# A change to a kernel

A Trainium2 kernel in raw Bass. Each change is traced through the code before it is run; then its result is given, and at the end why.

## The inputs

From the reference program:

~~~python
kernel_name = 'mk_seq_postln_d1_jaxref_r8_22b81a'
_drawn_inputs = setup_inputs
def setup_inputs(seed: int=0):
    np.random.seed(seed)
    _w = jnp.asarray
    def _L0_attn_setup():
        import jax, jax.numpy as jnp
        import numpy as np
        DIM = 512
        N_HEADS = 32
        N_KV_HEADS = 8
        HEAD_DIM = DIM // N_HEADS
        N_REP = N_HEADS // N_KV_HEADS
        ROPE_BASE = 500000.0
        B, S = (2, 256)
        def _rope_cos_sin(seq_len, head_dim):
            inv_freq = 1.0 / ROPE_BASE ** (jnp.arange(0, head_dim, 2, dtype=jnp.float32) / head_dim)
            t = jnp.arange(seq_len, dtype=jnp.float32)
            freqs = jnp.outer(t, inv_freq)
            return (jnp.cos(freqs), jnp.sin(freqs))
        def _apply_rope(x, cos, sin):
            half = x.shape[-1] // 2
            x1, x2 = (x[..., :half], x[..., half:])
            return jnp.concatenate([x1 * cos - x2 * sin, x2 * cos + x1 * sin], axis=-1)
        key = jax.random.key(seed)
        k1, k2, k3 = jax.random.split(key, 3)
        x = jax.random.normal(k1, (B, S, DIM), dtype=jnp.float32)
        qkv_out = (N_HEADS + 2 * N_KV_HEADS) * HEAD_DIM
        w_qkv = jax.random.normal(k2, (qkv_out, DIM), dtype=jnp.float32) * DIM ** (-0.5)
        w_o = jax.random.normal(k3, (DIM, DIM), dtype=jnp.float32) * DIM ** (-0.5)
        return {'x': x, 'w_qkv': w_qkv, 'w_o': w_o}
    _L0_attn_in = _L0_attn_setup()
    def _L0_ffn_setup():
        import jax, jax.numpy as jnp
        import numpy as np
        B, S, D, O, E, R = (4, 256, 512, 512, 8, 16)
        SCALING = 32.0 / 16.0
        MAX_THRESHOLD = 0.125
        key = jax.random.key(seed)
        ks = jax.random.split(key, 8)
        return {'x': jax.random.normal(ks[0], (B, S, D), jnp.float32), 'W_base': jax.random.normal(ks[1], (O, D), jnp.float32) * (1.0 / np.sqrt(D)), 'b_base': jax.random.normal(ks[2], (O,), jnp.float32) * 0.02, 'W_gate': jax.random.normal(ks[3], (E, D), jnp.float32) * (1.0 / np.sqrt(D)), 'W_thr': jax.random.normal(ks[4], (D,), jnp.float32) * (1.0 / np.sqrt(D)), 'b_thr': jax.random.normal(ks[5], (1,), jnp.float32) * 0.02, 'A_w': jax.random.normal(ks[6], (E, R, D), jnp.float32) * (1.0 / np.sqrt(D)), 'B_w': jax.random.normal(ks[7], (E, O, R), jnp.float32) * (1.0 / np.sqrt(R))}
    _L0_ffn_in = _L0_ffn_setup()
    _d = {'L0_attn_x': _L0_attn_in['x'], 'L0_attn_w_qkv': _L0_attn_in['w_qkv'], 'L0_attn_w_o': _L0_attn_in['w_o'], 'L0_ffn_W_base': _L0_ffn_in['W_base'], 'L0_ffn_b_base': _L0_ffn_in['b_base'], 'L0_ffn_W_gate': _L0_ffn_in['W_gate'], 'L0_ffn_W_thr': _L0_ffn_in['W_thr'], 'L0_ffn_b_thr': _L0_ffn_in['b_thr'], 'L0_ffn_A_w': _L0_ffn_in['A_w'], 'L0_ffn_B_w': _L0_ffn_in['B_w']}
    _x0 = _d['L0_attn_x']
    _d['L0_attn_x'] = jax.random.normal(jax.random.fold_in(jax.random.key(seed), 1), (4, 256, 512), dtype=_x0.dtype)
    del _x0
    return _d
def setup_inputs(seed=0):
    import zlib
    import numpy as np
    out = dict(_drawn_inputs(seed))
    spreads = {}
    factors = {'L0_ffn_b_base': 5.53}
    for name, (base, spread) in spreads.items():
        noise = np.random.default_rng([zlib.crc32(name.encode()), seed]).standard_normal(out[name].shape)
        drawn = base * np.exp(spread * noise) if base else spread * noise
        out[name] = jnp.asarray(drawn.astype(out[name].dtype))
    for name, factor in factors.items():
        out[name] = (out[name] * factor).astype(out[name].dtype)
    return out
~~~

## The kernel

This version passes the check below. Parts that the changes do not touch are left out, as marked.

~~~python
from contextlib import ExitStack
import math
import concourse.bass as bass
from concourse import mybir
F32 = mybir.dt.float32
F32R = mybir.dt.float32r
BF16 = mybir.dt.bfloat16
F16 = mybir.dt.float16
ALU = mybir.AluOpType
ACT = mybir.ActivationFunctionType
AX = mybir.AxisListType
P = 128
B, S, D = 4, 256, 512
NT = S // P
KC = D // P
G, R, DH = 8, 4, 16
H = G * R
QK = (R + 1) * P
QKV = QK + G * DH
E, LR = 8, 16
AG = E * LR + E + 2
EPS = 1e-5
SCALING = 2.0
MAX_THRESHOLD = 0.125
SCALE = 1.0 / math.sqrt(DH)
LIFT = math.log(1024.0) / SCALE
Q_PARTS = (0, 1, 0, 1, 2, 0)
K_PARTS = (0, 0, 1, 1, 0, 2)
ROWS = 16 * len(Q_PARTS)
VC = 3 * DH + 1
UNITS = B * G
# ... lines 32 to 39 stand in the diff
        def sb(name, shape, dt):
            return ctx.enter_context(nc.sbuf_tensor(name, shape, dt))
        def sem(name):
            return ctx.enter_context(nc.semaphore(name))
        raw = sb("raw", [P, 3, QKV], F32)
        wq_hi, wq_lo = (sb(n, [P, KC, QKV], F32R) for n in ("wq_hi", "wq_lo"))
        wo_hi, wo_lo = (sb(n, [P, KC, D], F32R) for n in ("wo_hi", "wo_lo"))
        wb_hi, wb_lo = (sb(n, [P, KC, D], F32R) for n in ("wb_hi", "wb_lo"))
        ag_hi, ag_lo = (sb(n, [P, KC, AG], F32R) for n in ("ag_hi", "ag_lo"))
        bw_hi, bw_lo = (sb(n, [P, D], F32R) for n in ("bw_hi", "bw_lo"))
        xT_raw = sb("xT_raw", [P, KC, S], F32)
        xT_hi, xT_lo = (sb(n, [P, KC, S], F32R) for n in ("xT_hi", "xT_lo"))
# ... lines 52 to 57 left out
        k_aug = [sb(f"k_aug{i}", [ROWS + 2, G, S], BF16) for i in range(2)]
        v_aug = sb("v_aug", [P, V_RING, NT, G, VC], BF16)
        v_rest = sb("v_rest", [P, NT, G, DH], F32)
        neg_max = sb("neg_max", [P, 2, NT, 4 * R], F32)
        m_part = [sb(f"m_part{i}", [NT * 4 * R, P], BF16) for i in range(2)]
        prob = sb("prob", [P, 2, PCOLS], F32)
# ... lines 64 to 67 left out
        attn = sb("attn", [P, NT, D], F32)
        aT_hi, aT_lo = (sb(n, [P, NT, KC, P], F32R) for n in ("aT_hi", "aT_lo"))
        s_buf = sb("s_buf", [P, NT, D], F32)
        y_buf = sb("y_buf", [P, NT, D], F32)
        stats = sb("stats", [P, NT, 6], F32)
# ... lines 73 to 78 stand in the diff
        gate_c = sb("gate_c", [P, 2, NT], F32)
        gate_r = sb("gate_r", [P, 2, NT], F32)
        gate_t = sb("gate_t", [P, NT], F32)
        gate_w = sb("gate_w", [P, NT, E], F32)
        w_sum = sb("w_sum", [P, NT], F32)
        w_inv = sb("w_inv", [P, NT], F32)
        h_w = sb("h_w", [P, NT, E * LR], F32)
        hT_hi, hT_lo = (sb(n, [P, NT, P], F32R) for n in ("hT_hi", "hT_lo"))
        ident = sb("ident", [P, P], F32)
        ident_b = sb("ident_b", [P, P], BF16)
        mask_b = sb("mask_b", [P, P], BF16)
        b_row = sb("b_row", [P, D], F32)
        b_thr = sb("b_thr", [P, 1], F32)
        tables = sb("tables", [P, 2, S], F32)
        half = sb("half", [P, NT], F32)
        score = [ctx.enter_context(nc.psum_tensor(f"score{i}", [P, 512], F32)) for i in range(2)]
        st_a = ctx.enter_context(nc.psum_tensor("st_a", [P, 1024], F32))
# ... lines 96 to 102 stand in the diff
        raw_lo = sem("raw_lo")
        xT_in, x_in, small_in = sem("xT_in"), sem("x_in"), sem("small_in")
        xT_hi_done, xT_lo_done = sem("xT_hi_done"), sem("xT_lo_done")
        consts, ones = sem("consts"), sem("ones")
        acc_full, acc_free = sem("acc_full"), sem("acc_free")
        turn_full, turn_free = sem("turn_full"), sem("turn_free")
# ... lines 109 to 113 left out
        score_full, score_free = sem("score_full"), sem("score_free")
        st_full, exp_done, masked, p1_done = sem("st_full"), sem("exp_done"), sem("masked"), sem("p1_done")
        p2_dve, p2_pool = sem("p2_dve"), sem("p2_pool")
        pv_done, o_evac, o_scaled = sem("pv_done"), sem("o_evac"), sem("o_scaled")
        turn_hi = sem("turn_hi")
        stat_done, rstd_done, ln_done, yb_done = sem("stat_done"), sem("rstd_done"), sem("ln_done"), sem("yb_done")
# ... lines 120 to 152 stand in the diff
        chunks += [(ag, KC * AG, ag_hi[:, :, :].rearrange("p k n -> p (k n)"),
                    ag_lo[:, :, :].rearrange("p k n -> p (k n)"), 1.0)]
        chunks += [(bw, D, bw_hi[:, :], bw_lo[:, :], SCALING)]
        chunk_step = {n: 1 + (n - KC) for n in range(KC, len(chunks))}
        block = ctx.enter_context(nc.Block())
        @block.sync
        def _(sp):
# ... lines 160 to 180 left out
            def fill_max(b, half_):
                n = 2 * b + half_
                sp.wait_ge(turn_free, nth(("max", b, half_), TURN) + 1)
                for c in range(2):
                    for t in range(NT):
                        sp.dma_start(q_aug[b % 2][ROWS + c:ROWS + c + 1, 4 * R * half_:4 * R * (half_ + 1), t * P:(t + 1) * P],
                                     m_part[c][t * 4 * R:(t + 1) * 4 * R, :]).then_inc(max_in[n % 2], 16)
            load_xT(0)
            for n in range(3):
                load_chunk(n)
            sp.dma_start(tables[:, :, :], tab).then_inc(small_in, 16)
            sp.dma_start(b_row[:, :], bbase).then_inc(small_in, 16)
# ... lines 193 to 204 stand in the diff
                            sp.wait_ge(acc_free, nth(("wo", b - 1, 1), ACC) + 1)
                        sp.dma_start(x_tok[:, :, :], x[b]).then_inc(x_in, 16)
                for kind, b, t in tasks(j):
                    if kind == "split":
# ... lines 209 to 217 left out
        def _(pe):
            def take(task, kinds, full, free):
                n = nth(task, kinds)
                if n:
                    pe.wait_ge(free, n)
            def three(dst, a_hi, a_lo, b_hi, b_lo, first, last):
# ... lines 224 to 286 stand in the diff
                pe.wait_ge(p1_done, u + 1)
                pe.wait_ge(p2_dve, u + 1)
                pe.wait_ge(p2_pool, u + 1)
# ... lines 290 to 296 left out
                for t in range(NT):
                    for r in range(R):
                        dst = o_view[:, R * t + r, :]
                        at = [(r * S + t * P, 0)] + ([(R * S + r * P, 1)] if t else [])
                        for c, kb in at:
                            for pp in (p1, p2):
                                last = pe.matmul(dst, pp[:, i, c:c + P], v[kb], start=(kb == 0 and pp is p1),
                                                 stop=((c, kb) == at[-1] and pp is p2))
                last.then_inc(pv_done, 1)
# ... lines 306 to 362 stand in the diff
            def high(n):
                act.wait_ge(raw_in[n % 3], 16 * (n // 3 + 1))
                _, cols, hi, _, scale = chunks[n]
                act.activation(hi, raw[:, n % 3, 0:cols], ACT.Copy, scale=scale).then_inc(raw_hi, 1)
# ... lines 367 to 371 left out
            def qkv(b, i):
                act.wait_ge(acc_full, nth(("qkv", b, i), ACC) + 1)
                n = 3 * b + i
                if n:
                    act.wait_ge(rope_done, n)
                w = 2 * S if i < 2 else S
                act.activation(swapped[0:64, 0:w], acc[64:128, 0:w], ACT.Copy).then_inc(swap_done, 1)
                act.activation(swapped[64:128, 0:w], acc[0:64, 0:w], ACT.Copy).then_inc(swap_done, 1)
                if i == 2:
                    if b >= V_RING:
                        act.wait_ge(pv_done, G * (b - V_RING + 1))
                    v = v_aug[:, b % V_RING, :, :, :]
                    src = acc[:, S:2 * S].rearrange("p (t g d) -> p t g d", t=NT, g=G)
# ... lines 385 to 399 stand in the diff
                if u >= 2:
                    act.wait_ge(pv_done, u - 1)
                act.activation(p1[:, i, :], prob[:, i, :], ACT.Copy).then_inc(p1_done, 1)
            def turned(task):
                kind, b, t = task
                act.wait_ge(turn_full, nth(task, TURN) + 1)
                if kind == "attnT" and b:
# ... lines 407 to 425 stand in the diff
                    act.wait_ge(consts, 4)
                for t in range(NT):
                    act.activation(gate_e[:, t, :], h_raw[:, t, E * LR:E * LR + E], ACT.Exp, bias=neg_top[:, t:t + 1],
                                   accum_out=gate_c[:, 0, t:t + 1]).then_inc(gate_act, 1)
                act.activation(gate_c[:, 1, :], h_raw[:, :, AG - 2], ACT.Exp, scale=-1.0,
                               bias=b_thr[:, 0:1]).then_inc(gate_act, 1)
# ... lines 432 to 436 left out
            def split_second(b):
                act.wait_ge(rest_done, b + 1)
                act.activation(part[1][:, :, :], qk[:, :, :], ACT.Copy).then_inc(part_done, 1)
            x_high(0)
            for n in range(KC):
                high(n)
            for i in range(3):
# ... lines 444 to 459 stand in the diff
                    if kind == "qkv":
                        qkv(b, t)
# ... lines 462 to 471 stand in the diff
                        gate(b)
        @block.vector
        def _(dve):
            links = [0]
            def link(ins):
                links[0] += 1
                ins.then_inc(dve_chain, 1)
                dve.wait_ge(dve_chain, links[0])
# ... lines 480 to 488 left out
            def qkv(b, i):
# ... lines 490 to 502 left out
                if i == 2:
                    ins = dve.tensor_tensor(v_rest[:, :, :, :],
                                            acc[:, S:2 * S].rearrange("p (t g d) -> p t g d", t=NT, g=G),
                                            v_aug[:, b % V_RING, :, :, 0:DH], ALU.subtract)
                    ins.then_inc(v_step, 1)
# ... lines 508 to 531 stand in the diff
            def second_part(u):
                i = u % 2
                dve.wait_ge(p1_done, u + 1)
                c = slice(0, R * S)
                dve.tensor_tensor(p2[:, i, c], prob[:, i, c], p1[:, i, c], ALU.subtract).then_inc(p2_dve, 1)
            def gather(u):
                i = u % 2
                dve.wait_ge(pv_done, u + 1)
                if u >= 2:
                    dve.wait_ge(o_scaled, u - 1)
                dve.tensor_reduce(o_sum[:, i, :, :], o_view[:, :, 0:3 * DH].rearrange("p n (c d) -> p n d c", c=3),
                                  AX.X, ALU.add).then_inc(o_evac, 1)
                dve.reciprocal(o_inv[:, i, :], o_view[:, :, 3 * DH]).then_inc(o_evac, 1)
            def turned(task):
# ... lines 546 to 555 stand in the diff
                dve.wait_ge(acc_full, nth(task, ACC) + 1)
                if kind == "wo":
                    dve.wait_ge(x_in, 16 * (b + 1))
# ... lines 559 to 561 left out
                else:
                    dve.wait_ge(yb_done, NT * b + t + 1)
                    res, dst = s_buf[:, t, :], y_buf[:, t, :]
                dve.tensor_tensor(dst, acc[:, :], res, ALU.add).then_inc(acc_free, 1)
# ... lines 566 to 591 stand in the diff
                if b:
                    dve.wait_ge(turn_full, nth(("hT", b - 1, NT - 1), TURN) + 1)
                for t in range(NT):
                    ins = dve.tensor_tensor(h_w[:, t, :].rearrange("p (e r) -> p e r", e=E),
# ... lines 596 to 638 stand in the diff
            def link(ins):
                links[0] += 1
                ins.then_inc(pool_chain, 1)
                pool.wait_ge(pool_chain, links[0])
# ... lines 643 to 653 left out
            def qkv(b, i):
                n = 3 * b + i
                tiles = 2 if i < 2 else 1
                w = tiles * S
                pool.wait_ge(swap_done, 2 * n + 2)
                sin = tables[:, 1:2, :].broadcast_to([P, tiles, S])
                swap = swapped[:, 0:w].rearrange("p (i t) -> p i t", i=tiles)
                link(pool.tensor_tensor(swap, swap, sin, ALU.mult))
                pool.wait_ge(acc_free, nth(("qkv", b, i), ACC) + 1)
                if b and i == 0:
                    pool.wait_ge(part_done, 3 * b)
                pool.tensor_tensor(qk[:, 2 * i:2 * i + tiles, :].rearrange("p i t -> p (i t)"), roped_cos[:, 0:w],
                                   swapped[:, 0:w], ALU.add).then_inc(rope_done, 1)
                if i == 2:
                    pool.wait_ge(v_step, 4 * b + 3)
                    pool.tensor_tensor(v_aug[:, b % V_RING, :, :, 2 * DH:3 * DH], v_rest[:, :, :, :],
                                       v_aug[:, b % V_RING, :, :, DH:2 * DH], ALU.subtract).then_inc(v_step, 1)
# ... lines 671 to 688 left out
            def scale(u):
                b, g = divmod(u, G)
                i = u % 2
                pool.wait_ge(o_evac, 2 * u + 2)
                if b and g == 0:
                    pool.wait_ge(turn_full, nth(("attnT", b - 1, NT - 1), TURN) + 1)
                dst = attn[:, :, g * R * DH:(g + 1) * R * DH].rearrange("p t (r d) -> p t r d", r=R)
                src = o_sum[:, i, :, :].rearrange("p (t r) d -> p t r d", t=NT)
                inv = o_inv[:, i, :].rearrange("p (t r) -> p t r", t=NT).unsqueeze(3).broadcast_to([P, NT, R, DH])
                pool.tensor_tensor(dst, src, inv, ALU.mult).then_inc(o_scaled, 1)
# ... lines 699 to 710 stand in the diff
                    mask(j - LAG_ST)
                for task in tasks(j):
                    kind, b, t = task
                    if kind == "qkv":
# ... lines 715 to 717 left out
                    if kind == "wo":
                        inverse_deviation(4 * b + t, t)
                    if kind == "ffn":
                        inverse_deviation(4 * b + 2 + t, t)
# ... lines 722 to 729 stand in the diff
    import concourse.bacc as bacc
    from concourse.bass_utils import run_bass_kernel_spmd
    x = np.asarray(L0_attn_x)
    half_, freq, group = np.meshgrid(np.arange(2), np.arange(DH // 2), np.arange(G), indexing="ij")
# ... lines 734 to 769 left out
~~~

## The check

Each version is built for the chip and then run in the instruction-level simulator with its race detector on. The run must end, and the outputs must be finite and agree with the reference within bounds. A version can fail by a data race, a semaphore race, a deadlock, NaN or inf, wrong values, a read of memory that it has not written, or a refusal by the build. The simulator fills memory that was never written with NaN and refuses most reads of bytes that still belong to an earlier tile.

## Change 1, to the kernel above

~~~diff
--- before.py
+++ after.py
@@ -32,8 +32,8 @@
 PCOLS = R * S + R * P
 MASKED = -1e37
 V_RING = 3
-LAG_ST, LAG_SPLIT, LAG_PV = 6, 7, 8
-STEPS = UNITS + 2 * G
+LAG_ST, LAG_SPLIT, LAG_PV, LAG_GATHER = 6, 7, 8, 9
+STEPS = UNITS + 2 * G + 1
 def build(nc, xT, x, wqkv, wo, wb, ag, bw, bbase, bthr, tab, out):
     ctx = ExitStack()
     with ctx:
@@ -73,6 +73,7 @@
         mean_var = sb("mean_var", [P, NT, 2], F32)
         var_eps = sb("var_eps", [P, NT], F32)
         rstd = sb("rstd", [P, NT], F32)
+        shift = sb("shift", [P, NT], F32)
         h_raw = sb("h_raw", [P, NT, AG], F32)
         neg_top = sb("neg_top", [P, NT], F32)
         gate_e = sb("gate_e", [P, NT, E], F32)
@@ -96,7 +97,7 @@
         st_b = ctx.enter_context(nc.psum_tensor("st_b", [P, 512], F32))
         o_ps = ctx.enter_context(nc.psum_tensor("o_ps", [P, 512], F32))
         acc = ctx.enter_context(nc.psum_tensor("acc", [P, 512], F32))
-        turn = ctx.enter_context(nc.psum_tensor("turn", [P, 512], F32))
+        turn_ps = ctx.enter_context(nc.psum_tensor("turn", [P, 512], F32))
         o_view = o_ps[:, 0:NT * R * VC].rearrange("p (n c) -> p n c", c=VC)
         raw_in = [sem(f"raw_in{i}") for i in range(3)]
         raw_hi = sem("raw_hi")
@@ -120,33 +121,39 @@
         gate_act, gate_dve, hw_done = sem("gate_act"), sem("gate_dve"), sem("hw_done")
         dve_chain, pool_chain = sem("dve_chain"), sem("pool_chain")
         stored = [sem(f"stored{i}") for i in range(NT)]
+        ACC, TURN = ("qkv", "wo", "adapt", "ffn"), ("max", "attnT", "yT", "hT")
         def tasks(j):
             todo = []
             if j % 4 == 0 and 0 < j <= UNITS:
                 todo.append(("max", (j - 1) // G, (j // 4 - 1) % 2))
             for b in range(B):
                 first = G * (b - 1)
-                if b and j in (first + 2, first + 3, first + 4):
-                    todo.append(("qkv", b, j - first - 2))
-                if b and j == first + 5:
-                    todo.append(("split", b, 0))
+                if b:
+                    todo += {
+                        first: [("qkv", b, 0)],
+                        first + 3: [("qkv", b, 1)],
+                        first + 5: [("qkv", b, 2)],
+                        first + 6: [("split", b, 0)],
+                    }.get(j, [])
                 t0 = G * b + 16
                 todo += {
                     t0: [("attnT", b, 0), ("attnT", b, 1)],
                     t0 + 1: [("wo", b, 0)],
                     t0 + 2: [("norm1", b, 0), ("wo", b, 1)],
                     t0 + 3: [("norm1", b, 1), ("yT", b, 0), ("yT", b, 1)],
-                    t0 + 4: [("adapt", b, 0), ("adapt", b, 1)],
-                    t0 + 5: [("gate", b, 0), ("hT", b, 0), ("hT", b, 1)],
-                    t0 + 6: [("ffn", b, 0)],
-                    t0 + 7: [("norm2", b, 0), ("ffn", b, 1), ("norm2", b, 1)],
+                    t0 + 4: [("adapt", b, 0)],
+                    t0 + 5: [("gate", b, 0)],
+                    t0 + 6: [("hT", b, 0), ("hT", b, 1), ("ffn", b, 0)],
+                    t0 + 7: [("norm2", b, 0), ("ffn", b, 1)],
+                    t0 + 8: [("norm2", b, 1)],
                 }.get(j, [])
             return todo
+        def turns(j):
+            return [t for t in tasks(j) if t[0] in TURN]
         prologue = [("qkv", 0, 0), ("qkv", 0, 1), ("qkv", 0, 2), ("split", 0, 0)]
-        order = prologue + [t for j in range(STEPS + 8) for t in tasks(j)]
+        order = prologue + [t for j in range(STEPS) for t in tasks(j)]
         def nth(task, kinds):
             return sum(t[0] in kinds for t in order[:order.index(task)])
-        ACC, TURN = ("qkv", "wo", "adapt", "ffn"), ("max", "attnT", "yT", "hT")
         chunks = [(wqkv[:, k, :], QKV, wq_hi[:, k, :], wq_lo[:, k, :], 1.0) for k in range(KC)]
         chunks += [(wo[:, k, :], D, wo_hi[:, k, :], wo_lo[:, k, :], 1.0) for k in range(KC)]
         chunks += [(wb[:, k, :], D, wb_hi[:, k, :], wb_lo[:, k, :], 1.0) for k in range(KC)]
@@ -193,12 +200,12 @@
             sp.dma_start(b_thr[:, :], bthr).then_inc(small_in, 16)
             load_chunk(3)
             fill_aug(0)
-            for j in range(STEPS + 8):
+            for j in range(STEPS):
                 for n in chunk_step:
                     if chunk_step[n] == j + 1:
                         load_chunk(n)
                 for b in range(B):
-                    if j == G * (b - 1) and b:
+                    if b and j == max(G * (b - 1) - 3, 0):
                         load_xT(b)
                     if j == G * b + 14:
                         if b:
@@ -224,63 +231,88 @@
                 pe.matmul(dst, a_hi, b_hi, start=first, stop=False)
                 pe.matmul(dst, a_hi, b_lo, start=False, stop=False)
                 return pe.matmul(dst, a_lo, b_hi, start=False, stop=last)
-            def qkv(b, i):
-                take(("qkv", b, i), ACC, acc_full, acc_free)
-                pe.wait_ge(xT_hi_done, b + 1)
-                pe.wait_ge(xT_lo_done, b + 1)
-                for tile in ((2 * i, 2 * i + 1) if i < 2 else (R,)):
-                    dst = acc[:, (tile % 2) * S:(tile % 2 + 1) * S] if i < 2 else acc[:, 0:S]
-                    for k in range(KC):
-                        if b == 0 and i == 0 and tile == 0:
-                            pe.wait_ge(raw_hi, k + 1)
-                            pe.wait_ge(raw_lo, k + 1)
-                        c = slice(tile * P, (tile + 1) * P)
-                        last = three(dst, wq_hi[:, k, c], wq_lo[:, k, c], xT_hi[:, k, :], xT_lo[:, k, :],
-                                     k == 0, k == KC - 1)
-                if i == 2:
-                    for t in range(NT):
+            def dense_quarter(task, q):
+                kind, b, t = task
+                if q == 0:
+                    take(task, ACC, acc_full, acc_free)
+                if kind == "qkv":
+                    if q == 0 and t == 0:
+                        pe.wait_ge(xT_hi_done, b + 1)
+                        pe.wait_ge(xT_lo_done, b + 1)
+                    if t < 2:
+                        tile, ks, dst = 2 * t + q // 2, (2 * (q % 2), 2 * (q % 2) + 1), acc[:, (q // 2) * S:(q // 2 + 1) * S]
+                    elif q < 2:
+                        tile, ks, dst = R, (2 * q, 2 * q + 1), acc[:, 0:S]
+                    if t < 2 or q < 2:
+                        for k in ks:
+                            if b == 0 and t == 0 and q < 2:
+                                pe.wait_ge(raw_hi, k + 1)
+                                pe.wait_ge(raw_lo, k + 1)
+                            c = slice(tile * P, (tile + 1) * P)
+                            last = three(dst, wq_hi[:, k, c], wq_lo[:, k, c], xT_hi[:, k, :], xT_lo[:, k, :],
+                                         k == 0, k == KC - 1)
+                    else:
                         for k in range(KC):
-                            c = slice(t * P, (t + 1) * P)
-                            last = three(acc[:, S + t * P:S + (t + 1) * P], xT_hi[:, k, c], xT_lo[:, k, c],
+                            c = slice((q - 2) * P, (q - 1) * P)
+                            last = three(acc[:, S + (q - 2) * P:S + (q - 1) * P], xT_hi[:, k, c], xT_lo[:, k, c],
                                          wq_hi[:, k, QK:QKV], wq_lo[:, k, QK:QKV], k == 0, k == KC - 1)
-                last.then_inc(acc_full, 1)
-            def scores(u):
+                elif kind == "adapt":
+                    tt = q // 2
+                    pe.wait_ge(turn_free, nth(("yT", b, tt), TURN) + 1)
+                    for k in (2 * (q % 2), 2 * (q % 2) + 1):
+                        if b == 0 and q == 0:
+                            pe.wait_ge(raw_lo, 3 * KC + 1)
+                        last = three(acc[:, tt * S:tt * S + AG], aT_hi[:, tt, k, :], aT_lo[:, tt, k, :],
+                                     ag_hi[:, k, :], ag_lo[:, k, :], k == 0, k == KC - 1)
+                else:
+                    if q == 0:
+                        pe.wait_ge(turn_free, nth(("attnT" if kind == "wo" else "yT", b, t), TURN) + 1)
+                        if b == 0 and t == 0:
+                            pe.wait_ge(raw_lo, 2 * KC if kind == "wo" else 3 * KC + 2)
+                    hi, lo = (wo_hi, wo_lo) if kind == "wo" else (wb_hi, wb_lo)
+                    last = three(acc[:, :], aT_hi[:, t, q, :], aT_lo[:, t, q, :], hi[:, q, :], lo[:, q, :],
+                                 q == 0, q == KC - 1 and kind == "wo")
+                    if kind == "ffn" and q == KC - 1:
+                        pe.wait_ge(turn_free, nth(("hT", b, t), TURN) + 1)
+                        last = three(acc[:, :], hT_hi[:, t, :], hT_lo[:, t, :], bw_hi[:, :], bw_lo[:, :], False, True)
+                if q == 3:
+                    last.then_inc(acc_full, 1)
+            def scores(u, n):
                 b, g = divmod(u, G)
-                if g == 0:
+                if g == 0 and n == 0:
                     pe.wait_ge(aug_in[b % 2], 16 * 12 * (b // 2 + 1))
                     if b == 0:
                         pe.wait_ge(consts, 3)
                 q, k = q_aug[b % 2], k_aug[b % 2]
-                for n, (t, heads) in enumerate(((0, (0, 1, 2, 3)), (1, (0, 1)), (1, (2, 3)))):
-                    use = 3 * u + n
-                    if use >= 2:
-                        pe.wait_ge(score_free, use - 1)
-                    width = (t + 1) * P
-                    for i, r in enumerate(heads):
-                        pe.matmul(score[use % 2][:, i * width:(i + 1) * width],
-                                  q[0:ROWS, R * g + r, t * P:(t + 1) * P], k[0:ROWS, g, 0:width],
-                                  start=True, stop=False)
-                        last = pe.matmul(score[use % 2][:, (i + 1) * width - P:(i + 1) * width],
-                                         ident_b[:, :], mask_b[:, :], start=False, stop=True)
-                    last.then_inc(score_full, 1)
-            def scores_t(u):
+                t, heads = ((0, (0, 1, 2, 3)), (1, (0, 1)), (1, (2, 3)))[n]
+                use = 3 * u + n
+                if use >= 2:
+                    pe.wait_ge(score_free, use - 1)
+                width = (t + 1) * P
+                for i, r in enumerate(heads):
+                    pe.matmul(score[use % 2][:, i * width:(i + 1) * width],
+                              q[0:ROWS, R * g + r, t * P:(t + 1) * P], k[0:ROWS, g, 0:width],
+                              start=True, stop=False)
+                    last = pe.matmul(score[use % 2][:, (i + 1) * width - P:(i + 1) * width],
+                                     ident_b[:, :], mask_b[:, :], start=False, stop=True)
+                last.then_inc(score_full, 1)
+            def scores_t(u, late):
                 b, g = divmod(u, G)
-                if g % 4 == 0:
+                if g % 4 == 0 and not late:
                     n = 2 * b + g // 4
                     pe.wait_ge(max_in[n % 2], 64 * (n // 2 + 1))
                 if u == 0:
                     pe.wait_ge(ones, 2)
                 if u:
-                    pe.wait_ge(exp_done, 2 * u - 1)
+                    pe.wait_ge(exp_done, 2 * u if late else 2 * u - 1)
                 q, k = q_aug[b % 2], k_aug[b % 2]
-                for i in range(2):
-                    last = pe.matmul(st_a[:, i * 512:(i + 1) * 512], k[:, g, 0:P],
-                                     q[:, R * g + 2 * i:R * g + 2 * i + 2, :], start=True, stop=True)
+                if late:
+                    last = pe.matmul(st_b[:, :], k[:, g, P:S], q[:, R * g:R * g + R, P:S], start=True, stop=True)
+                else:
+                    for i in range(2):
+                        last = pe.matmul(st_a[:, i * 512:(i + 1) * 512], k[:, g, 0:P],
+                                         q[:, R * g + 2 * i:R * g + 2 * i + 2, :], start=True, stop=True)
                 last.then_inc(st_full, 1)
-                if u:
-                    pe.wait_ge(exp_done, 2 * u)
-                pe.matmul(st_b[:, :], k[:, g, P:S], q[:, R * g:R * g + R, P:S],
-                          start=True, stop=True).then_inc(st_full, 1)
             def values(u):
                 b, g = divmod(u, G)
                 i = u % 2
@@ -306,57 +338,56 @@
             def max_turn(b, half_):
                 take(("max", b, half_), TURN, turn_full, turn_free)
                 pe.wait_ge(score_free, 3 * 4 * (2 * b + half_ + 1))
-                pe.transpose(turn[0:NT * 4 * R, 0:P], neg_max[:, half_, :, :].rearrange("p t h -> p (t h)"),
+                pe.transpose(turn_ps[0:NT * 4 * R, 0:P], neg_max[:, half_, :, :].rearrange("p t h -> p (t h)"),
                              ident[:, :]).then_inc(turn_full, 1)
             def turn_rows(task, src, ready, count):
                 take(task, TURN, turn_full, turn_free)
                 pe.wait_ge(ready, count)
                 for k in range(KC):
-                    last = pe.transpose(turn[:, k * P:(k + 1) * P], src[:, k * P:(k + 1) * P], ident[:, :])
+                    last = pe.transpose(turn_ps[:, k * P:(k + 1) * P], src[:, k * P:(k + 1) * P], ident[:, :])
                 last.then_inc(turn_full, 1)
-            def dense(task, hi, lo, extra=False):
-                _, b, t = task
-                take(task, ACC, acc_full, acc_free)
-                pe.wait_ge(turn_free, nth(("attnT" if task[0] == "wo" else "yT", b, t), TURN) + 1)
-                if b == 0 and t == 0:
-                    pe.wait_ge(raw_lo, {"wo": 8, "adapt": 13, "ffn": 14}[task[0]])
-                    pe.wait_ge(raw_hi, {"wo": 8, "adapt": 13, "ffn": 14}[task[0]])
-                n = hi.shape[2]
-                for k in range(KC):
-                    last = three(acc[:, 0:n], aT_hi[:, t, k, :], aT_lo[:, t, k, :], hi[:, k, :], lo[:, k, :],
-                                 k == 0, k == KC - 1 and not extra)
-                if extra:
-                    pe.wait_ge(turn_free, nth(("hT", b, t), TURN) + 1)
-                    last = three(acc[:, :], hT_hi[:, t, :], hT_lo[:, t, :], bw_hi[:, :], bw_lo[:, :], False, True)
-                last.then_inc(acc_full, 1)
+            def turn(j, n):
+                if n >= len(turns(j)):
+                    return
+                task = turns(j)[n]
+                kind, b, t = task
+                if kind == "max":
+                    max_turn(b, t)
+                if kind == "attnT":
+                    turn_rows(task, attn[:, t, :], o_scaled, G * (b + 1))
+                if kind == "yT":
+                    turn_rows(task, y_buf[:, t, :], ln_done, 4 * b + t + 1)
+                if kind == "hT":
+                    take(task, TURN, turn_full, turn_free)
+                    pe.wait_ge(hw_done, b + 1)
+                    pe.transpose(turn_ps[:, 0:P], h_w[:, t, :], ident[:, :]).then_inc(turn_full, 1)
+            def dense(j, q):
+                for task in tasks(j):
+                    if task[0] in ACC:
+                        dense_quarter(task, q)
             for i in range(3):
-                qkv(0, i)
-            for j in range(STEPS + 8):
-                if j < UNITS:
-                    scores(j)
-                if 0 <= j - LAG_ST < UNITS:
-                    scores_t(j - LAG_ST)
-                for task in tasks(j):
-                    kind, b, t = task
-                    if kind == "qkv":
-                        qkv(b, t)
-                    if kind == "max":
-                        max_turn(b, t)
-                    if kind == "attnT":
-                        turn_rows(task, attn[:, t, :], o_scaled, G * (b + 1))
-                    if kind == "yT":
-                        turn_rows(task, y_buf[:, t, :], ln_done, 4 * b + t + 1)
-                    if kind == "hT":
-                        take(task, TURN, turn_full, turn_free)
-                        pe.wait_ge(hw_done, b + 1)
-                        pe.transpose(turn[:, 0:P], h_w[:, t, :], ident[:, :]).then_inc(turn_full, 1)
-                    if kind == "wo":
-                        dense(task, wo_hi, wo_lo)
-                    if kind == "adapt":
-                        dense(task, ag_hi, ag_lo)
-                    if kind == "ffn":
-                        dense(task, wb_hi, wb_lo, extra=True)
-                if 0 <= j - LAG_PV < UNITS:
+                for q in range(4):
+                    dense_quarter(("qkv", 0, i), q)
+            for j in range(STEPS):
+                first, second, third = j < UNITS, 0 <= j - LAG_ST < UNITS, 0 <= j - LAG_PV < UNITS
+                if first:
+                    scores(j, 0)
+                dense(j, 0)
+                turn(j, 0)
+                if first:
+                    scores(j, 1)
+                dense(j, 1)
+                if second:
+                    scores_t(j - LAG_ST, False)
+                turn(j, 1)
+                dense(j, 2)
+                if first:
+                    scores(j, 2)
+                turn(j, 2)
+                dense(j, 3)
+                if second:
+                    scores_t(j - LAG_ST, True)
+                if third:
                     values(j - LAG_PV)
         @block.scalar
         def _(act):
@@ -385,15 +416,17 @@
                     act.activation(v[:, :, :, 0:DH], src, ACT.Copy).then_inc(v_step, 1)
                     act.wait_ge(v_step, 4 * b + 2)
                     act.activation(v[:, :, :, DH:2 * DH], v_rest[:, :, :, :], ACT.Copy).then_inc(v_step, 1)
-            def exps(u):
+            def exps(u, late):
                 i = u % 2
-                if u >= 2:
-                    act.wait_ge(p2_dve, u - 1)
-                    act.wait_ge(p2_pool, u - 1)
-                act.wait_ge(st_full, 2 * u + 1)
-                act.activation(prob[:, i, 0:R * S], st_a[:, :], ACT.Exp, scale=SCALE).then_inc(exp_done, 1)
-                act.wait_ge(st_full, 2 * u + 2)
-                act.activation(prob[:, i, R * S:PCOLS], st_b[:, :], ACT.Exp, scale=SCALE).then_inc(exp_done, 1)
+                if not late:
+                    if u >= 2:
+                        act.wait_ge(p2_dve, u - 1)
+                        act.wait_ge(p2_pool, u - 1)
+                    act.wait_ge(st_full, 2 * u + 1)
+                    act.activation(prob[:, i, 0:R * S], st_a[:, :], ACT.Exp, scale=SCALE).then_inc(exp_done, 1)
+                else:
+                    act.wait_ge(st_full, 2 * u + 2)
+                    act.activation(prob[:, i, R * S:PCOLS], st_b[:, :], ACT.Exp, scale=SCALE).then_inc(exp_done, 1)
             def first_part(u):
                 i = u % 2
                 act.wait_ge(masked, 2 * u + 2)
@@ -407,19 +440,31 @@
                     act.wait_ge(acc_full, nth(("ffn", b - 1, t), ACC) + 1)
                 if kind == "yT":
                     act.wait_ge(acc_full, nth(("wo", b, t), ACC) + 1)
-                act.activation(aT_hi[:, t, :, :].rearrange("p k q -> p (k q)"), turn[:, :], ACT.Copy).then_inc(turn_hi, 1)
+                act.activation(aT_hi[:, t, :, :].rearrange("p k q -> p (k q)"), turn_ps[:, :], ACT.Copy).then_inc(turn_hi, 1)
             def h_turned(task):
                 kind, b, t = task
                 act.wait_ge(turn_full, nth(task, TURN) + 1)
                 if b:
                     act.wait_ge(acc_full, nth(("ffn", b - 1, t), ACC) + 1)
-                act.activation(hT_hi[:, t, :], turn[:, 0:P], ACT.Copy).then_inc(turn_hi, 1)
+                act.activation(hT_hi[:, t, :], turn_ps[:, 0:P], ACT.Copy).then_inc(turn_hi, 1)
             def adapt(task):
                 kind, b, t = task
                 act.wait_ge(acc_full, nth(task, ACC) + 1)
                 if b:
                     act.wait_ge(hw_done, b)
-                act.activation(h_raw[:, t, :], acc[:, 0:AG], ACT.Copy).then_inc(acc_free, 1)
+                act.activation(h_raw[:, :, :], acc[:, :].rearrange("p (t n) -> p t n", t=NT)[:, :, 0:AG],
+                               ACT.Copy).then_inc(acc_free, 1)
+            def normalize(n, src, dst, t):
+                act.wait_ge(rstd_done, n + 1)
+                act.activation(dst, src, ACT.Identity, bias=shift[:, t:t + 1],
+                               scale=rstd[:, t:t + 1]).then_inc(ln_done, 1)
+            def turn(j, n):
+                if n < len(turns(j)):
+                    task = turns(j)[n]
+                    if task[0] in ("attnT", "yT"):
+                        turned(task)
+                    if task[0] == "hT":
+                        h_turned(task)
             def gate(b):
                 act.wait_ge(gate_dve, b + 1)
                 if b == 0:
@@ -444,16 +489,26 @@
                 qkv(0, i)
             split_first(0)
             split_second(0)
-            for j in range(STEPS + 8):
+            for j in range(STEPS):
+                for kind, b, t in tasks(j):
+                    if kind == "norm1":
+                        normalize(4 * b + t, s_buf[:, t, :], y_buf[:, t, :], t)
+                    if kind == "norm2":
+                        normalize(4 * b + 2 + t, y_buf[:, t, :], s_buf[:, t, :], t)
                 if 0 <= j - LAG_SPLIT < UNITS:
                     first_part(j - LAG_SPLIT)
+                turn(j, 0)
                 if 0 <= j - LAG_ST < UNITS:
-                    exps(j - LAG_ST)
+                    exps(j - LAG_ST, False)
+                turn(j, 1)
+                turn(j, 2)
+                if 0 <= j - LAG_ST < UNITS:
+                    exps(j - LAG_ST, True)
                 for n in chunk_step:
                     if chunk_step[n] == j:
                         high(n)
                 for b in range(1, B):
-                    if j == G * (b - 1) + 1:
+                    if j == G * (b - 1) - 1 or (b == 1 and j == 0):
                         x_high(b)
                 for task in tasks(j):
                     kind, b, t = task
@@ -462,10 +517,6 @@
                     if kind == "split":
                         split_first(b)
                         split_second(b)
-                    if kind in ("attnT", "yT"):
-                        turned(task)
-                    if kind == "hT":
-                        h_turned(task)
                     if kind == "adapt":
                         adapt(task)
                     if kind == "gate":
@@ -508,24 +559,24 @@
                     dve.wait_ge(v_step, 4 * b + 2)
                     ins = dve.engine_nop()
                 ins.then_inc(acc_free, 1)
-            def maxima(u):
+            def maximum(u, i):
                 b, g = divmod(u, G)
                 n = u // 4
-                if u % 4 == 0 and n >= 2:
+                if u % 4 == 0 and i == 0 and n >= 2:
                     dve.wait_ge(turn_full, nth(("max", (n - 2) // 2, n % 2), TURN) + 1)
-                for i, (t, first, heads) in enumerate(((0, 0, 4), (1, 0, 2), (1, 2, 2))):
-                    use = 3 * u + i
-                    dve.wait_ge(score_full, use + 1)
-                    at = R * (g % 4) + first
-                    dve.tensor_reduce(neg_max[:, n % 2, t, at:at + heads],
-                                      score[use % 2][:, :].rearrange("p (h k) -> p h k", h=heads), AX.X, ALU.max,
-                                      negate=True).then_inc(score_free, 1)
+                t, first, heads = ((0, 0, 4), (1, 0, 2), (1, 2, 2))[i]
+                use = 3 * u + i
+                dve.wait_ge(score_full, use + 1)
+                at = R * (g % 4) + first
+                dve.tensor_reduce(neg_max[:, n % 2, t, at:at + heads],
+                                  score[use % 2][:, :].rearrange("p (h k) -> p h k", h=heads), AX.X, ALU.max,
+                                  negate=True).then_inc(score_free, 1)
             def max_parts(b, half_):
                 n = 2 * b + half_
                 dve.wait_ge(turn_full, nth(("max", b, half_), TURN) + 1)
                 if n:
                     dve.wait_ge(max_in[(n - 1) % 2], 64 * ((n - 1) // 2 + 1))
-                src = turn[0:NT * 4 * R, 0:P]
+                src = turn_ps[0:NT * 4 * R, 0:P]
                 link(dve.tensor_scalar(m_part[0][:, :], src, LIFT, None, ALU.add))
                 dve.scalar_tensor_tensor(m_part[1][:, :], src, LIFT, m_part[0][:, :], ALU.add,
                                          ALU.subtract).then_inc(turn_free, 1)
@@ -546,10 +597,10 @@
                 kind, b, t = task
                 dve.wait_ge(turn_hi, nth(task, ("attnT", "yT", "hT")) + 1)
                 if kind == "hT":
-                    hi, lo, src = hT_hi[:, t, :], hT_lo[:, t, :], turn[:, 0:P]
+                    hi, lo, src = hT_hi[:, t, :], hT_lo[:, t, :], turn_ps[:, 0:P]
                 else:
                     hi, lo = (x_[:, t, :, :].rearrange("p k q -> p (k q)") for x_ in (aT_hi, aT_lo))
-                    src = turn[:, :]
+                    src = turn_ps[:, :]
                 dve.tensor_tensor(lo, src, hi.bitcast(F32), ALU.subtract).then_inc(turn_free, 1)
             def statistics(task):
                 kind, b, t = task
@@ -566,26 +617,36 @@
                 dve.wait_ge(acc_free, nth(task, ACC) + 1)
                 link(dve.bn_stats(stats[:, t, :], dst))
                 dve.bn_aggr(mean_var[:, t, :], stats[:, t, :]).then_inc(stat_done, 1)
-            def normalize(n, src, dst, t):
-                dve.wait_ge(rstd_done, n + 1)
-                dve.tensor_scalar(dst, src, mean_var[:, t, 0:1], rstd[:, t:t + 1], ALU.subtract,
-                                  ALU.mult).then_inc(ln_done, 1)
-            def gate(b):
-                dve.wait_ge(acc_free, nth(("adapt", b, NT - 1), ACC) + 1)
+            def chained(ins):
+                links[0] += 1
+                ins.then_inc(dve_chain, 1)
+            def after_chained():
+                dve.wait_ge(dve_chain, links[0])
+            wide = [P, NT, E]
+            def gate_top(b):
+                dve.wait_ge(acc_free, nth(("adapt", b, 0), ACC) + 1)
                 dve.tensor_reduce(neg_top[:, :], h_raw[:, :, E * LR:E * LR + E], AX.X, ALU.max,
                                   negate=True).then_inc(gate_dve, 1)
+            def gate_one(b):
                 dve.wait_ge(gate_act, 3 * (b + 1))
-                link(dve.tensor_scalar(gate_c[:, 1, :], gate_c[:, 1, :], 1.0, None, ALU.add))
+                chained(dve.tensor_scalar(gate_c[:, 1, :], gate_c[:, 1, :], 1.0, None, ALU.add))
+            def gate_inverse(b):
+                after_chained()
                 link(dve.reciprocal(gate_r[:, :, :], gate_c[:, :, :]))
-                wide = [P, NT, E]
-                link(dve.tensor_scalar(gate_t[:, :], gate_r[:, 1, :], MAX_THRESHOLD, None, ALU.mult))
-                link(dve.tensor_tensor(gate_w[:, :, :], gate_e[:, :, :],
-                                       gate_r[:, 0, :].unsqueeze(2).broadcast_to(wide), ALU.mult))
+                dve.tensor_scalar(gate_t[:, :], gate_r[:, 1, :], MAX_THRESHOLD, None, ALU.mult)
+                chained(dve.tensor_tensor(gate_w[:, :, :], gate_e[:, :, :],
+                                          gate_r[:, 0, :].unsqueeze(2).broadcast_to(wide), ALU.mult))
+            def gate_threshold(b):
+                after_chained()
                 link(dve.tensor_tensor(gate_w[:, :, :], gate_w[:, :, :],
                                        gate_t[:, :].unsqueeze(2).broadcast_to(wide), ALU.subtract))
-                link(dve.tensor_scalar(gate_w[:, :, :], gate_w[:, :, :], 0.0, None, ALU.max))
+                chained(dve.tensor_scalar(gate_w[:, :, :], gate_w[:, :, :], 0.0, None, ALU.max))
+            def gate_sum(b):
+                after_chained()
                 link(dve.tensor_reduce(w_sum[:, :], gate_w[:, :, :], AX.X, ALU.add))
-                link(dve.scalar_tensor_tensor(w_sum[:, :], w_sum[:, :], 0.0, w_sum[:, :], ALU.is_equal, ALU.add))
+                chained(dve.scalar_tensor_tensor(w_sum[:, :], w_sum[:, :], 0.0, w_sum[:, :], ALU.is_equal, ALU.add))
+            def gate_weights(b):
+                after_chained()
                 link(dve.reciprocal(w_inv[:, :], w_sum[:, :]))
                 link(dve.tensor_tensor(gate_w[:, :, :], gate_w[:, :, :],
                                        w_inv[:, :].unsqueeze(2).broadcast_to(wide), ALU.mult))
@@ -596,43 +657,58 @@
                                             h_raw[:, t, 0:E * LR].rearrange("p (e r) -> p e r", e=E),
                                             gate_w[:, t, :].unsqueeze(2).broadcast_to([P, E, LR]), ALU.mult)
                 ins.then_inc(hw_done, 1)
-            for i in range(2):
-                dve.memset(k_aug[i][ROWS:ROWS + 2, :, :], 1.0).then_inc(ones, 1)
-            dve.memset(v_aug[:, :, :, :, 3 * DH:VC], 1.0).then_inc(ones, 1)
+            def turn(j, n):
+                if n < len(turns(j)):
+                    task = turns(j)[n]
+                    if task[0] == "max":
+                        max_parts(task[1], task[2])
+                    else:
+                        turned(task)
             x_low(0)
             for n in range(KC):
                 low(n)
             for i in range(3):
                 qkv(0, i)
-            for j in range(STEPS + 8):
-                if j < UNITS:
-                    maxima(j)
+            for j in range(STEPS):
+                first = j < UNITS
+                gates = [b for kind, b, t in tasks(j) if kind == "gate"]
+                for b in gates:
+                    gate_top(b)
+                if first:
+                    maximum(j, 0)
+                if 0 <= j - LAG_GATHER < UNITS:
+                    gather(j - LAG_GATHER)
+                for b in gates:
+                    gate_one(b)
+                turn(j, 0)
                 if 0 <= j - LAG_SPLIT < UNITS:
                     second_part(j - LAG_SPLIT)
+                for b in gates:
+                    gate_inverse(b)
+                if first:
+                    maximum(j, 1)
+                for b in gates:
+                    gate_threshold(b)
+                turn(j, 1)
+                if first:
+                    maximum(j, 2)
+                for b in gates:
+                    gate_sum(b)
+                turn(j, 2)
                 for n in chunk_step:
                     if chunk_step[n] == j:
                         low(n)
                 for b in range(1, B):
-                    if j == G * (b - 1) + 1:
+                    if j == G * (b - 1) - 1 or (b == 1 and j == 0):
                         x_low(b)
                 for task in tasks(j):
                     kind, b, t = task
                     if kind == "qkv":
                         qkv(b, t)
-                    if kind == "max":
-                        max_parts(b, t)
-                    if kind in ("attnT", "yT", "hT"):
-                        turned(task)
                     if kind in ("wo", "ffn"):
                         statistics(task)
-                    if kind == "norm1":
-                        normalize(4 * b + t, s_buf[:, t, :], y_buf[:, t, :], t)
-                    if kind == "norm2":
-                        normalize(4 * b + 2 + t, y_buf[:, t, :], s_buf[:, t, :], t)
-                    if kind == "gate":
-                        gate(b)
-                if 0 <= j - LAG_PV < UNITS:
-                    gather(j - LAG_PV)
+                for b in gates:
+                    gate_weights(b)
         @block.gpsimd
         def _(pool):
             links = [0]
@@ -699,12 +775,15 @@
             def inverse_deviation(n, t):
                 pool.wait_ge(stat_done, n + 1)
                 link(pool.tensor_scalar(var_eps[:, t:t + 1], mean_var[:, t, 1:2], EPS, 0.0, ALU.add, ALU.add))
-                pool.tensor_tensor(rstd[:, t:t + 1], var_eps[:, t:t + 1], half[:, t:t + 1],
-                                   ALU.pow).then_inc(rstd_done, 1)
+                link(pool.tensor_tensor(rstd[:, t:t + 1], var_eps[:, t:t + 1], half[:, t:t + 1], ALU.pow))
+                pool.tensor_scalar(shift[:, t:t + 1], mean_var[:, t, 0:1], rstd[:, t:t + 1], -1.0, ALU.mult,
+                                   ALU.mult).then_inc(rstd_done, 1)
             for i in range(3):
                 qkv(0, i)
             split(0)
-            for j in range(STEPS + 8):
+            for j in range(STEPS):
+                if 0 <= j - LAG_GATHER < UNITS:
+                    scale(j - LAG_GATHER)
                 if 0 <= j - LAG_SPLIT < UNITS:
                     second_part(j - LAG_SPLIT)
                 if 0 <= j - LAG_ST < UNITS:
@@ -722,8 +801,6 @@
                     if kind == "norm1":
                         pool.wait_ge(ln_done, 4 * b + t + 1)
                         pool.tensor_tensor(s_buf[:, t, :], y_buf[:, t, :], b_row[:, :], ALU.add).then_inc(yb_done, 1)
-                if 0 <= j - LAG_PV < UNITS:
-                    scale(j - LAG_PV)
 def kernel(L0_attn_x, L0_attn_w_qkv, L0_attn_w_o, L0_ffn_W_base, L0_ffn_b_base, L0_ffn_W_gate, L0_ffn_W_thr,
            L0_ffn_b_thr, L0_ffn_A_w, L0_ffn_B_w):
     import numpy as np
~~~

### Trace

1. The diff, in order.
 - Constants: `LAG_GATHER = 9`, `STEPS = UNITS + 2 * G + 1` = 32 + 16 + 1 = 49. The loops now run to STEPS, where they ran to STEPS + 8 = 56.
 - `shift` [P, NT] F32 is added in SBUF, 8 bytes per partition. The PSUM handle `turn` becomes `turn_ps`.
 - `tasks`: qkv moves to first, first+3 and first+5, split to first+6. There is one adapt per batch; hT and norm2 move later.
 - sync: `load_xT(b)` at `max(G * (b - 1) - 3, 0)`.
 - PE: `dense_quarter`, `scores(u, n)` and `scores_t(u, late)` are interleaved in quarters; `turn(j, n)`.
 - ACT: `exps(u, late)`, `normalize` using `shift`, adapt copying both tiles at once, and `x_high(b)` at `G*(b-1)-1`, or 0 for b = 1.
 - DVE: `maximum(u, i)`, the gate cut into stages, `normalize` removed, three memsets that increment `ones` removed, `x_low` moved.
 - Pool: `inverse_deviation` writes `shift`; `scale` runs at the step's start with lag 9.

2. Step count. The last unit is 31, and its gather is at j = 31 + 9 = 40. For b = 3, t0 = 24 + 16 = 40, so norm2 of tile 1 is at t0 + 8 = 48, the last trip of range(49). attnT for b = 3 is at j = 40, where PE waits `o_scaled` >= 32. The scale of u = 31 is at the head of Pool's j = 40, after DVE's gather at j = 40, and that gather needs only values(31) at PE's j = 39. The counts fit.

3. adapt. Tile tt goes to `acc[:, tt*S : tt*S+AG]` with AG = 128 + 8 + 2 = 138, so columns 0..137 and 256..393, both in one 2 KiB bank. Does the second tile's start at q = 2 damage the first? The Trainium skill's PSUM page says a first matmul clears written bits over the bank, not data. Tile 0 has finished accumulating at q = 1, so its sums remain. The ACT copy views acc as [p, 2, 256][:, :, 0:138], which matches `h_raw`'s [P, NT, AG]. This closes.

4. normalize on ACT. It computes rstd·x + shift, with shift = mean·rstd·(-1). `shift` is written on Pool after a `link` on rstd, and its increment of `rstd_done` is what ACT waits for. `rstd` is complete by then because `link` waits on `pool_chain`. Each [P, 1] operand is in SBUF. The values hold.

5. Step j = 0, PE against DVE. tasks(0): the max condition needs 0 < j. For b = 1, first = 8·0 = 0, so `first: [("qkv", b, 0)]` yields ("qkv", 1, 0) at j = 0. For b = 2, first = 8; no t0 key is 0.
 PE's j = 0 in order: `scores(0, 0)`, `dense(0, 0)`, `turn(0, 0)` (empty), `scores(0, 1)`, `dense(0, 1)`, and so on.
 `dense(0, 0)` calls `dense_quarter(("qkv", 1, 0), 0)`. nth in ACC is 3, so `take` waits for `acc_free` >= 3; the prologue's three qkvs give that. Then `q == 0 and t == 0` leads to
 `pe.wait_ge(xT_hi_done, b + 1)` and `pe.wait_ge(xT_lo_done, b + 1)`, both >= 2.

6. Who raises `xT_lo_done` to 2? The low half is DVE's `x_low`, called as `x_low(0)` in the prologue and `x_low(b)` in the loop. The body is left out, but the passing code waits for b + 1 as one count per batch. For b = 1 the call stands under `if j == G * (b - 1) - 1 or (b == 1 and j == 0)`: G·0 - 1 = -1 is never met, so it is j = 0.
 Where in DVE's j = 0? The printed order is `maximum(0, 0)`, (gather skipped), `turn(0, 0)` empty, (second_part skipped, as 0 - 7 < 0), `maximum(0, 1)`, `turn(0, 1)`, `maximum(0, 2)`, `turn(0, 2)`, the low chunks, then `x_low(1)`.

7. Does DVE get that far? `maximum(0, 0)`: use = 0, waits `score_full` >= 1. PE's `scores(0, 0)` gives 1, provided `aug_in` and `consts` arrive, and it stands before the stuck point. `maximum(0, 1)`: use = 1, `dve.wait_ge(score_full, 2)`. Only `scores(0, 1)` makes the second increment, and PE issues it after `dense(0, 0)`.
 So PE stands at `xT_lo_done` >= 2 before `scores(0, 1)`; DVE stands at `score_full` >= 2 before `x_low(1)`. Each waits for an instruction that follows the other's wait on an in-order queue. No DMA or other engine makes either increment in the printed lines.

8. Could the high half alone release it? ACT at j = 0 has first_part and exps skipped (lags 7 and 6) and then calls `x_high(1)`, so `xT_hi_done` can reach 2. The low wait is separate. In the version before, qkv(1, 0) stood at j = 2 and `x_low(1)` at j = 1, and PE issued a step's three scores before its qkv, so no such cycle existed. For b = 2, first = 8 and `x_low(2)` is at j = 7, a step earlier; b = 3 likewise at 15 against 16. Only b = 1 closes the cycle.

9. The removed memsets. `dve.memset(k_aug[i][ROWS:ROWS + 2, :, :], 1.0).then_inc(ones, 1)` twice and the one for `v_aug`'s column 3·DH are gone, and no added line writes them. PE's `scores_t(0, False)` at j = 6 still has `if u == 0: pe.wait_ge(ones, 2)`. In the passing code the first two increments are exactly the two k_aug memsets, so the wait had no other printed source. With none, PE would stop there too, ahead of any read of those rows. This is a second, later hang, behind step 7's.

10. Anything that fails before j = 0? Prologue qkvs run q = 0..3 per task. For t = 0: tile 0 with k = 0, 1 then 2, 3, then tile 1 the same way; `raw_hi` and `raw_lo` are waited for at q < 2, covering k = 0..3. For t = 2: tile R = 4 in columns 0..255, then v rows at q = 2, 3 into columns 256..383 and 384..511. Each accumulation finishes before the next start in that bank. `acc_full` rises once, at q = 3. `take` counts 0, 1, 2 match. DVE's `x_low(0)`, `low` and `qkv` keep their order. Nothing earlier breaks.

11. Weighing. The cycle at j = 0 is fixed by program order on two queues and does not depend on timing; the missing `ones` would stop PE at j = 6 by itself. Values, bank use and the new ACT normalization hold up. The forecast is a hang: PE at `xT_lo_done` >= 2, DVE at `score_full` >= 2.

Verdict before the run: it deadlocks (chance of passing: 2 in 100).

### Result

The version deadlocked.

~~~text
DeadlockException: Deadlock detected!
simulate(): machine quiescent with 44 timeline(s) still parked — deadlock:
  core 0 I-2811: parked on SemWait { wait: SyncWait { sync_type: semaphore, id: 112, ant_name: Some("acc_full"), wait_mode: sem_ge_imm, wait_value: Some(4), wait_reg: None }, receive_overhead_ns: 4 }
  core 0 I-325: parked on SemWait { wait: SyncWait { sync_type: semaphore, id: 109, ant_name: Some("xT_lo_done"), wait_mode: sem_ge_imm, wait_value: Some(2), wait_reg: None }, receive_overhead_ns: 29 }
  core 0 I-3338: parked on SemWait { wait: SyncWait { sync_type: semaphore, id: 125, ant_name: Some("score_full"), wait_mode: sem_ge_imm, wait_value: Some(2), wait_reg: None }, receive_overhead_ns: 7 }
[cut]
~~~

## Trying a fix

Steps 5 to 7: I-325 is PE's `xT_lo_done` >= 2, I-3338 DVE's `score_full` >= 2; I-2811 awaits the resulting `acc_full` 4. The printed list is cut. Moving qkv(1, 0) behind `x_low(1)` cures this; step 9's removed `ones` memsets must return too.

~~~diff
--- before.py
+++ after.py
@@ -131,5 +131,5 @@
                 if b:
                     todo += {
-                        first: [("qkv", b, 0)],
+                        max(first, 1): [("qkv", b, 0)],
                         first + 3: [("qkv", b, 1)],
                         first + 5: [("qkv", b, 2)],
@@ -665,4 +665,7 @@
                     else:
                         turned(task)
+            for i in range(2):
+                dve.memset(k_aug[i][ROWS:ROWS + 2, :, :], 1.0).then_inc(ones, 1)
+            dve.memset(v_aug[:, :, :, :, 3 * DH:VC], 1.0).then_inc(ones, 1)
             x_low(0)
             for n in range(KC):
~~~

At j = 0 PE now issues all three scores, so DVE reaches `x_low(1)`; PE needs it only at j = 1. The key 1 collides with neither 3 nor 5, and every step keeps at most one `ACC` task. The restored memsets supply `ones` and the constant rows and column. The risk is a race or stall further on, hidden so far: the staged gate leaves `gate_t` without its own increment, and left-out waits matter. The printed counts close. Chance of passing: 85 in 100.

The patched version passed the check.

The simulator run bears out the forecast: with both hunks neither the cycle nor a later stall is left, and the staged gate raised no race. Neither hunk was tested alone, and the patched version was not run on a chip. The patch cures both faults; it gives up only the placing of `("qkv", 1, 0)` in step 0. Another place to mend may be DVE's `x_low(1)`, called ahead of `maximum(0, 1)`; this was not run, and it rests on the waits in the left-out body of `x_low`.

## Why change 1 failed

The rule comes from the code: a wait holds everything behind it on its queue. Before the change each step's three scores were issued ahead of its qkv, which kept PE's wait for the low half from holding back the scores that DVE needed. The second rule is a matter of count: a wait for at least 2 on `ones` can pass only if instructions that supply both increments remain. A chip would hang too, since the Trainium skill's PSUM page calls VectorE's queue strict FIFO and has matmuls start in program order (chip not run).

The trace in hindsight. The forecast was right, by the real cause. Steps 5 to 7 decided it.

Step 2 has one false claim: "that gather needs only values(31)". `gather(31)` also has `dve.wait_ge(o_scaled, u - 1)`, that is 30. Step 1's "hT and norm2 move later" holds for norm2 only in tile 1; `("norm2", b, 0)` stays at `t0 + 7`. Neither slip touches the forecast.

Step 6 took the increments of `xT_lo_done` from the left-out body of `x_low`; the parked wait supports that. Step 9's missing `ones` was not reached in the failing run, and no run tested it alone; the patched version restores all three memsets, so it does not have that fault. Values and the ACT normalization are settled only as far as the patched version's simulation goes.

To carry over. When a change interleaves one engine's tasks between pieces of another task, list for the first trip each wait and its producer, in issue order on both queues, and treat the boundary batch (here b = 1) apart from the later ones. For a deleted initialization block, count the increments that its semaphore's waits still need.
